# A change to a kernel

A Trainium2 kernel in Tile for eight cores. Each change is traced through the code before it is run; then its result is given, and at the end why.

## The inputs

From the reference program:

~~~python
kernel_name = 'mk_macaron_d2_jaxref_r8_d865b0'
~~~

The reference program's inputs, by name, type and shape, before any split over the cores:

~~~text
L0_attn_x: bfloat16 [8, 256, 128]
L0_attn_Wq: bfloat16 [128, 128]
L0_attn_Wk: bfloat16 [128, 128]
L0_attn_Wv: bfloat16 [128, 128]
L0_attn_Wo: bfloat16 [128, 128]
L0_attn_Wbeta: bfloat16 [16, 128]
L0_attn_rms_weight: bfloat16 [128]
L0_ffn_gate_w: bfloat16 [8, 128]
L0_ffn_gate_b: bfloat16 [8]
L0_ffn_w1: bfloat16 [8, 128, 512]
L0_ffn_b1: bfloat16 [8, 512]
L0_ffn_w2: bfloat16 [8, 512, 128]
L0_ffn_b2: bfloat16 [8, 128]
L1_attn_w_qkv: bfloat16 [128, 384]
L1_attn_w_out: bfloat16 [128, 128]
L1_attn_b_out: bfloat16 [128]
L1_attn_gamma: bfloat16 [128]
L1_attn_beta: bfloat16 [128]
L1_ffn_Wg: bfloat16 [128, 8]
L1_ffn_W1: bfloat16 [8, 128, 256]
L1_ffn_W2: bfloat16 [8, 256, 128]
~~~

## The kernel

This version passes the check below. Parts that the changes do not touch are left out, as marked.

~~~python
import ml_dtypes
import numpy as np
from concourse import bass, mybir
F32 = mybir.dt.float32
BF = mybir.dt.bfloat16
A = mybir.AluOpType
AF = mybir.ActivationFunctionType
AX = mybir.AxisListType
NC8 = [list(range(8))]
def input_shard_spec():
    return {"L0_attn_x": (("core_a", "core_b", "hbm"), None, None)}
def kernel(tc, ins, outs):
    nc = tc.nc
    V, S, G, PE = nc.vector, nc.scalar, nc.gpsimd, nc.tensor
    cand = np.array([-1, -2, -3, -4, -6, -8, -11, -14, -18, -22, -27, -32, -38, -44, -50, -58], dtype=np.float64)
    t0 = np.tile((2.0 ** cand[::-1]), 8).astype(np.float32)
    tab = np.zeros((128, 20), np.float64)
    tab[:, 0] = t0
    edges = np.concatenate([[0.0], 2.0 ** cand[::-1], [1.0]])
    c1 = np.tile(np.arange(1, 17), 8)
    for r in range(1, 6):
        tab[:, 3 + r] = c1 * 16.0 ** -r
# ... lines 23 to 31 left out
    maskd_c = np.tile(np.kron(-np.eye(8), np.ones((8, 1))), (2, 1))
# ... lines 33 to 42 left out
    with ExitStack() as st:
# ... lines 44 to 47 left out
        py = st.enter_context(tc.psum_pool(name="py", bufs=1))
        pm = st.enter_context(tc.psum_pool(name="pm", bufs=1))
        dp = st.enter_context(tc.tile_pool(name="dram", bufs=1, space=bass.MemoryType.DRAM))
        def ct(shape, dt, name):
            return cp.tile(shape, dt, name=name)
# ... lines 53 to 70 left out
        for q in range(4):
# ... lines 72 to 74 left out
            if q == 0:
                nc.sync.dma_start(out=b2[:], in_=ins["L0_ffn_b2"][:, :])
        wraw = ct([128, 4, 128], BF, "wraw")
        for i, n in enumerate(["Wq", "Wk", "Wv", "Wo"]):
            nc.sync.dma_start(out=wraw[:, i, :], in_=ins["L0_attn_" + n][:, :])
        wbr = ct([16, 128], BF, "wbr")
        nc.sync.dma_start(out=wbr[:], in_=ins["L0_attn_Wbeta"][:, :])
        rmsw = ct([32, 4], BF, "rmsw")
        nc.gpsimd.dma_start(out=rmsw[:], in_=ins["L0_attn_rms_weight"][:].rearrange("(g p) -> p g", p=32))
# ... lines 84 to 86 left out
        Wg = ct([128, 8], BF, "Wg")
        nc.sync.dma_start(out=Wg[:], in_=ins["L1_ffn_Wg"][:, :])
        wqkv = ct([128, 16, 24], BF, "wqkv")
        nc.sync.dma_start(out=wqkv[:], in_=ins["L1_attn_w_qkv"][:, :].rearrange("d (n c) -> d n c", n=16))
        wout = ct([128, 128], BF, "wout")
        nc.sync.dma_start(out=wout[:], in_=ins["L1_attn_w_out"][:, :])
        def bc(name, key):
            r = ct([128, 128], BF, name)
            nc.gpsimd.dma_start(out=r[:], in_=ins[key][:].partition_broadcast(128))
            return r
        bout = bc("bout", "L1_attn_b_out")
        gam = bc("gam", "L1_attn_gamma")
        bet = bc("bet", "L1_attn_beta")
        ident = ct([128, 128], BF, "ident")
        V.tensor_copy(ident[:], identf)
        blkb = ct([128, 128], BF, "blkb")
        trib = ct([128, 128], BF, "trib")
        ones = ct([128, 128], F32, "ones")
        V.memset(ones[:], 1.0)
        cnt = [0]
        def mt(shape, dt=F32, tag="m"):
            cnt[0] += 1
            return pm.tile(shape, dt, name=f"pm{cnt[0]}", tag=tag)
        def at(shape, dt, tag):
            cnt[0] += 1
            return cur[0].tile(shape, dt, name=f"a_{tag}_{cnt[0]}", tag="a_" + tag)
        def hps(shape, dt):
            cnt[0] += 1
            return ph.tile(shape, dt, name=f"hx{cnt[0]}", tag="h")
        def pyt(i, shape, dt):
            cnt[0] += 1
            return py.tile(shape, dt, name=f"pyx{cnt[0]}", offset=2048 * i)
        def py2(shape, dt, tag):
            cnt[0] += 1
            k_ = py2i[0] % 2
            py2i[0] += 1
            return py.tile(shape, dt, name=f"pz{cnt[0]}", offset=4096 * k_)
        py2i = [0]
        cur = [None]
        def wt(shape, dt, tag):
            cnt[0] += 1
            return wp.tile(shape, dt, name=f"{tag}_{cnt[0]}", tag=tag)
        gwT = ct([128, 8], F32, "gwT")
        p = mt([128, 8], BF)
        PE.transpose(p[:], gwr[:], ident[:8, :8])
        V.tensor_copy(gwT[:], p[:])
        b1T = ct([128, 32], F32, "b1T")
        p = mt([128, 32], BF)
        PE.transpose(p[:], b1r[:], ident[:32, :32])
        V.tensor_copy(b1T[:], p[:])
        x = ct([128, 2, 128], F32, "x")
        V.tensor_copy(x[:], xin[:])
        eps5 = ct([128, 1], F32, "eps5")
        V.memset(eps5[:], 1e-5)
        eps6 = ct([128, 1], F32, "eps6")
        V.memset(eps6[:], 1e-6 * 2.0 ** -40)
        def rsqrt(dst, src, eps):
            if eps is None:
                S.activation(out=dst, in_=src, func=AF.Ln)
            else:
                S.activation(out=dst, in_=src, func=AF.Ln, bias=eps5[:, 0:1])
            S.activation(out=dst, in_=dst, func=AF.Exp, scale=-0.5)
        def stats(src):
            mv, rs = [], []
            for T in range(2):
                stt = wt([128, 6], F32, f"bnst{T}")
                m_ = wt([128, 2], F32, f"bnmv{T}")
                V.bn_stats(out=stt[:], in_=src[:, T, :])
                V.bn_aggr(out=m_[:], in_=stt[:])
                mv.append(m_)
            for T in range(2):
                r_ = wt([128, 1], F32, f"bnrs{T}")
                S.activation(out=r_[:], in_=mv[T][:, 1:2], func=AF.Ln, bias=eps5[:, 0:1])
                rs.append(r_)
            for T in range(2):
                S.activation(out=rs[T][:], in_=rs[T][:], func=AF.Exp, scale=-0.5)
            return mv, rs
        wz = ct([128, 512], BF, "wz")
        V.memset(wz[:], 1.0)
        def warm_pe(n):
            if n:
                p = mt([128, 512], F32)
                for _ in range(n):
                    PE.matmul(p[:], lhsT=wz[:, 0:128], rhs=wz[:], start=True, stop=True)
        def ln_T(src, want_f32=True, warm=0):
            xn = wt([128, 2, 128], F32, "xn")
            mv, rs = stats(src)
            warm_pe(warm)
            ps = []
            for T in range(2):
                V.tensor_scalar(out=xn[:, T, :], in0=src[:, T, :], scalar1=mv[T][:, 0:1], scalar2=rs[T][:, 0:1],
                                op0=A.subtract, op1=A.mult)
                p = hps([128, 128], F32)
                PE.transpose(p[:], xn[:, T, :], identf)
                ps.append(p)
            xT = wt([128, 256], BF, "xT")
            if not want_f32:
                V.tensor_copy(xT[:, 0:128], ps[0][:])
                S.copy(xT[:, 128:256], ps[1][:])
                return xn, xT, None
            xTf = wt([128, 256], F32, "xTf")
            V.tensor_copy(xTf[:, 0:128], ps[0][:])
            S.copy(xTf[:, 128:256], ps[1][:])
            V.tensor_copy(xT[:, 128:256], ps[1][:])
            S.copy(xT[:, 0:128], ps[0][:])
            return xn, xT, xTf
        def logits(xTf, gT):
            lp = mt([128, 2, 8], F32)
            for T in range(2):
                PE.matmul(lp[:, T, :], lhsT=xTf[:, T * 128:(T + 1) * 128], rhs=gT[:], start=True, stop=True)
            return lp
        def softmax(lg, extra=None):
            s8 = wt([128, 2, 8], F32, "s8")
            ls = wt([128, 2, 8], F32, "ls")
            sm = wt([128, 2], F32, "sm")
            ex = wt([128, 2, 8], F32, "ex")
            rc = wt([128, 2], F32, "rc")
            for T in range(2):
                V.max(out=s8[:, T, :], in_=lg[:, T, :])
            V.tensor_tensor(out=ls[:], in0=lg[:], in1=s8[:, :, 0:1].broadcast_to([128, 2, 8]), op=A.subtract)
            S.activation(out=ex[:], in_=ls[:], func=AF.Exp)
            if extra:
                extra(s8)
            V.tensor_reduce(out=sm[:], in_=ex[:], axis=AX.X, op=A.add)
            V.reciprocal(rc[:], sm[:])
            return s8, ex, rc
        def hid_mm(xT, Wa, e, c2, bank=None):
            cnt[0] += 1
            hp = hps([128, 2, 256], F32) if bank is None else mt([128, 2, 256], F32) if bank < 0 else pyt(bank, [128, 2, 256], F32)
            for i in range(2):
                c = c2 * 2 + i
                PE.matmul(hp[:, i, :], lhsT=Wa[:, e, c * 128:(c + 1) * 128], rhs=xT[:], start=True, stop=True)
            return hp
        def hid_act(hp, e, c2, bias, k):
            cnt[0] += 1
            hs = w2p.tile([128, 2, 256], BF, name=f"hs{cnt[0]}", tag="hs")
# ... lines 223 to 232 left out
        def ffn0(warm, hook=None):
            xn, xT, xTf = ln_T(x, warm=warm)
            lp = logits(xTf, gwT)
            bk = lambda k: (None, None, None, 2, 3)[k % 5]
            hp = {k: hid_mm(xT, w1, k // 2, k % 2, bk(k)) for k in range(5)}
            hs = {0: hid_act(hp[0], 0, 0, b1T, 0)}
            lg = wt([128, 2, 8], F32, "lg")
            V.tensor_tensor(out=lg[:], in0=lp[:], in1=gb[:].unsqueeze(1).broadcast_to([128, 2, 8]), op=A.add)
            mk = wt([128, 2, 8], F32, "mk")
            g = wt([128, 2, 8], F32, "g")
            def extra(s8):
                V.tensor_tensor(out=mk[:], in0=lg[:], in1=s8[:, :, 1:2].broadcast_to([128, 2, 8]), op=A.is_ge)
                hs[1] = hid_act(hp[1], 0, 1, b1T, 1)
            s8, ex, rc = softmax(lg, extra)
            V.tensor_tensor(out=mk[:], in0=mk[:], in1=ex[:], op=A.mult)
            V.scalar_tensor_tensor(out=g[:], in0=mk[:], scalar=0.5, in1=rc[:].unsqueeze(2).broadcast_to([128, 2, 8]), op0=A.mult, op1=A.mult)
            for k in range(2, 5):
                hs[k] = hid_act(hp[k], k // 2, k % 2, b1T, k)
            for e in range(8):
                y = pyt(e % 2, [128, 2, 128], F32)
                for T in range(2):
                    for c in range(4):
                        PE.matmul(y[:, T, :], lhsT=hs[2 * e + c // 2][:, c % 2, T * 128:(T + 1) * 128], rhs=w2[:, e, c, :],
                                  start=(c == 0), stop=(c == 3))
                for T in range(2):
                    V.scalar_tensor_tensor(out=x[:, T, :], in0=y[:, T, :], scalar=g[:, T, e:e + 1],
                                           in1=x[:, T, :], op0=A.mult, op1=A.add)
                for k in (2 * e + 5, 2 * e + 6):
                    if k < 16:
                        hp[k] = hid_mm(xT, w1, k // 2, k % 2, bk(k))
                        hs[k] = hid_act(hp[k], k // 2, k % 2, b1T, k)
                if e == 2:
                    gT = wt([8, 256], BF, "gT")
                    p = mt([8, 256], F32)
                    for T in range(2):
                        PE.transpose(p[:, T * 128:(T + 1) * 128], g[:, T, :], identf)
                    V.tensor_copy(gT[:], p[:])
                if e == 5:
                    bp = mt([128, 2, 128], F32)
                    for T in range(2):
                        PE.matmul(bp[:, T, :], lhsT=gT[:, T * 128:(T + 1) * 128], rhs=b2[:], start=True, stop=True)
                    V.tensor_tensor(out=x[:], in0=x[:], in1=bp[:], op=A.add)
                if e == 5 and hook:
                    hook()
        def ffn1(dst):
            xn, xT, xTf = ln_T(x, warm=8)
            lp = logits(xTf, WgT)
            hp = {e: hid_mm(xT, W1, e, 0, 2 if e == 3 else None) for e in range(4)}
            s8, ex, rc = softmax(lp)
            wrm = pyt(1, [128, 512], F32)
            def dummies(n):
                for _ in range(n):
                    PE.matmul(wrm[:], lhsT=wz[:, 0:128], rhs=wz[:], start=True, stop=True)
            dummies(2)
            prep = wt([128, 2, 8, 16], F32, "prep")
            rcb = rc[:].unsqueeze(2).broadcast_to([128, 2, 8])
            for T in range(2):
                V.tensor_tensor(out=prep[:, T], in0=ex[:, T].unsqueeze(2).broadcast_to([128, 8, 16]),
                                in1=rc[:, T:T + 1].unsqueeze(2).broadcast_to([128, 8, 16]), op=A.mult)
            cnt[0] += 1
            mine = cur[0].tile([128, 256], F32, name=f"mine{cnt[0]}", tag=f"mine{cnt[0]}")
            every = cur[0].tile([128, 8, 256], F32, name=f"every{cnt[0]}", tag=f"every{cnt[0]}")
            for T in range(2):
                p = mt([128, 128], F32) if T else pyt(3, [128, 128], F32)
                PE.transpose(p[:], prep[:, T].rearrange("p a b -> p (a b)"), identf)
                V.tensor_copy(mine[:, T * 128:T * 128 + 128], p[:])
            dummies(2)
            with tc.collective(replica_groups=NC8, shared_outs=[every[:]], sems=1) as cc:
                (recv,) = cc.sems
                cc.remote_dma_broadcast_einops(every[:], mine[:], remote_sem=recv, repeat="R p f -> S p R f")
                cc.wait_inc(recv, 16, acquire=[every[:]])
            pr = wt([128, 2, 8], F32, "pr")
            V.tensor_tensor(out=pr[:], in0=ex[:], in1=rcb, op=A.mult)
            prs = wt([128, 2, 8], F32, "prs")
            V.tensor_scalar(out=prs[:], in0=pr[:], scalar1=float(2.0 ** 60), scalar2=None, op0=A.mult)
            prh = wt([128, 2, 8], F32, "prh")
            V.tensor_scalar(out=prh[:], in0=pr[:], scalar1=0.5, scalar2=None, op0=A.mult)
            ysb = at([128, 8, 2, 128], BF, "ysb")
            hs = {e: hid_act(hp[e], e, 0, None, 0) for e in range(4)}
            ys = []
            for e in range(8):
                if e % 2 == 0:
                    y = pyt(e // 2, [128, 2, 2, 128], F32)
                    ys.append(y)
                if e + 4 < 8:
                    hp[e + 4] = hid_mm(xT, W1, e + 4, 0, -1 if e == 0 else None)
                    hs[e + 4] = hid_act(hp[e + 4], e + 4, 0, None, 0)
                for T in range(2):
                    for c in range(2):
                        PE.matmul(y[:, e % 2, T, :], lhsT=hs[e][:, c, T * 128:(T + 1) * 128], rhs=W2[:, e, c, :],
                                  start=(c == 0), stop=(c == 1))
                if e in (1, 3):
                    V.tensor_copy(ysb[:, e - 1:e + 1], y[:])
            NV = 1072
            NA = 2048 - NV
            ev = every[:].rearrange("p a b -> p (a b)")
            ge = at([128, NV], BF, "ge")
            ga = at([128, NA], BF, "ga")
            tD = tA = tabs[:, 0:1]
            rrs = []
            for rnd in range(6):
                cn = wt([128, 1], F32, f"cn{rnd % 2}")
                ca = wt([128, 1], F32, f"ca{rnd % 2}")
                S.activation(out=ga[:], in_=ev[:, NV:], func=AF.Sign, scale=-1.0, bias=tA, accum_out=ca[:])
                if rnd in (1, 2):
                    S.copy(ysb[:, 2 * rnd + 2:2 * rnd + 4], ys[rnd + 1][:])
                warm_pe(4)
                V.tensor_scalar(out=ge[:], in0=ev[:, :NV], scalar1=tD, scalar2=NA / 2.0 - 255.5,
                                op0=A.is_ge, op1=A.add, accum_out=cn[:])
                rr = wt([128, 1], BF if 0 < rnd < 5 else F32, f"rr{rnd}")
                if 0 < rnd < 5:
                    pd, pa = pyt(rnd % 2, [128, 1], F32), hps([128, 1], F32)
                    for t_ in (pd, pa):
                        PE.matmul(t_[:], lhsT=identf, rhs=B_[:, rnd:rnd + 1], start=True, stop=False, skip_group_check=True)
                        for q in range(1, rnd):
                            PE.matmul(t_[:], lhsT=bls[q - 1][:], rhs=rrs[q][:], start=False, stop=False, skip_group_check=True)
                V.scalar_tensor_tensor(out=rr[:], in0=ca[:], scalar=0.5, in1=cn[:], op0=A.mult, op1=A.is_le)
                rrs.append(rr)
                if rnd == 0:
                    rf = wt([128, 2], F32, "rf")
                    V.tensor_scalar(out=rf[:], in0=tabs[:, 2:4], scalar1=rr[:, 0:1], scalar2=None, op0=A.mult)
                    cpn = pyt(0, [128, 2], F32)
                    PE.matmul(cpn[:], lhsT=blks, rhs=rf[:], start=True, stop=True)
                    w_ = wt([128, 1], BF, "w_")
                    V.tensor_scalar(out=w_[:], in0=cpn[:, 1:2], scalar1=float(2.0 ** -58), scalar2=None, op0=A.add)
                    lo0 = wt([128, 1], F32, "lo0")
                    V.tensor_copy(lo0[:], cpn[:, 0:1])
                    thr1 = wt([128, 1], F32, "thr1")
                    V.scalar_tensor_tensor(out=thr1[:], in0=tabs[:, 4:5], scalar=w_[:, 0:1], in1=lo0[:], op0=A.mult, op1=A.add)
                    tD = tA = thr1[:, 0:1]
                    w32 = wt([128, 1], F32, "w32")
                    G.tensor_copy(w32[:], w_[:])
                    bls = [wt([128, 128], BF, f"bls{q}") for q in range(4)]
                    B_ = wt([128, 5], F32, "B_")
                    ds = wt([128, 2], F32, "ds")
                    for q in range(4):
                        G.tensor_scalar(out=bls[q][:], in0=blkb[:], scalar1=w32[:, 0:1], scalar2=16.0 ** -(q + 1), op0=A.mult, op1=A.mult)
                        if q == 0:
                            G.tensor_scalar(out=B_[:], in0=tabs[:, 4:9], scalar1=w32[:, 0:1], scalar2=lo0[:, 0:1], op0=A.mult, op1=A.add)
                        if q == 1:
                            G.tensor_scalar(out=ds[:], in0=tabs[:, 9:11], scalar1=w32[:, 0:1], scalar2=None, op0=A.mult)
                elif rnd < 5:
                    for t_ in (pd, pa):
                        PE.matmul(t_[:], lhsT=bls[rnd - 1][:], rhs=rr[:], start=False, stop=True, skip_group_check=True)
                    tS = wt([128, 1], F32, f"tS{rnd % 2}")
                    S.copy(tS[:], pa[:])
                    tD, tA = pd[:, 0:1], tS[:, 0:1]
                else:
                    lo16 = wt([128, 1], F32, "lo16")
                    S.activation(out=lo16[:], in_=tA, func=AF.Identity, scale=1.0 / 16.0, bias=ds[:, 1:2])
                    S.preload_act_table_set("natural_log_exp_and_others")
            V.scalar_tensor_tensor(out=lo16[:], in0=rr[:], scalar=ds[:, 0:1], in1=lo16[:], op0=A.mult, op1=A.add)
            lob = wt([128, 8], F32, "lob")
            V.tensor_scalar(out=lob[:], in0=picks, scalar1=lo16[:, 0:1], scalar2=None, op0=A.mult)
            tp = mt([128, 8], F32)
            PE.matmul(tp[:], lhsT=ones[:], rhs=lob[:], start=True, stop=True)
            f = wt([128, 2, 8], F32, "f")
            V.tensor_tensor(out=f[:], in0=pr[:], in1=tp[:].unsqueeze(1).broadcast_to([128, 2, 8]), op=A.is_ge)
            V.scalar_tensor_tensor(out=f[:], in0=f[:], scalar=float(2.0 ** -100), in1=prs[:], op0=A.max, op1=A.mult)
            mx = wt([128, 2], F32, "mx")
            V.tensor_reduce(out=mx[:], in_=f[:], axis=AX.X, op=A.max)
            g = wt([128, 2, 8], F32, "g")
            for T in range(2):
                V.scalar_tensor_tensor(out=g[:, T, :], in0=f[:, T, :], scalar=mx[:, T:T + 1], in1=prh[:, T, :], op0=A.is_ge, op1=A.mult)
            dg = at([128, 2, 8, 128], BF, "dg")
            for T in range(2):
                yo = mt([128, 128], F32) if T else hps([128, 128], F32)
                for e in range(8):
                    if e == 6 or (e == 7 and T == 0):
                        G.tensor_tensor(out=dg[:, T, e], in0=ident[:], in1=g[:, T, e:e + 1].broadcast_to([128, 128]), op=A.mult)
                    elif e in (2, 5, 7):
                        S.activation(out=dg[:, T, e], in_=ident[:], func=AF.Copy, scale=g[:, T, e:e + 1])
                    else:
                        V.tensor_scalar(out=dg[:, T, e], in0=ident[:], scalar1=g[:, T, e:e + 1], scalar2=None, op0=A.mult)
                    PE.matmul(yo[:], lhsT=dg[:, T, e], rhs=ysb[:, e, T, :], start=(e == 0), stop=(e == 7))
                if T == 0:
                    yo0 = yo
            V.tensor_tensor(out=dst[:, 0], in0=x[:, 0], in1=yo0[:], op=A.add)
            V.tensor_tensor(out=dst[:, 1], in0=x[:, 1], in1=yo[:], op=A.add)
        def silu_from(ps, out):
            th = wt([128, 2, 128], F32, "th")
            S.activation(out=th[:], in_=ps, func=AF.Exp, scale=-1.0)
            V.tensor_scalar(out=th[:], in0=th[:], scalar1=1.0, scalar2=None, op0=A.add)
            V.reciprocal(th[:], th[:])
            V.tensor_tensor(out=out, in0=th[:], in1=ps, op=A.mult)
        def attn0():
            xn, xT, _ = ln_T(x, False)
            xTb = xT[:].rearrange("p (a j t) -> p t a j", a=2, t=4)
            zp = [pyt(hh, [128, 4, 128], F32) for hh in range(2)]
            for t in range(8):
                for g in range(4):
                    PE.matmul(zp[t // 4][32 * g:32 * g + 32, t % 4, 0:100], lhsT=xTb[:, t // 2, t % 2], rhs=Wcat[:, g, :],
                              start=True, stop=True, tile_position=(0, 32 * g))
            H = [slice(0, 4), slice(4, 8)]
            ek = at([128, 8, 36], F32, "ek")
            sgk = at([128, 8, 36], F32, "sgk")
            sgv = at([128, 8, 32], F32, "sgv")
            zq = at([128, 8, 32], F32, "zq")
            sbt = at([128, 8, 4], F32, "sbt")
# ... lines 432 to 467 left out
            for s_ in range(7):
                n_ = 7 - s_
                o_ = off[s_]
                V.tensor_copy(kgt[:, :, o_:o_ + n_], kb[:, :, s_ + 1:8])
                (S.copy if s_ < 5 else V.tensor_copy)(kgs[:, :, o_:o_ + n_], kb[:, :, s_:s_ + 1].broadcast_to([128, 32, n_]))
            K = at([128, 8, 4, 8], F32, "K")
            V.tensor_tensor(out=K[:], in0=kv4, in1=nr[:].unsqueeze(3).broadcast_to([128, 8, 4, 8]), op=A.mult)
            Vv = at([128, 8, 4, 8], F32, "Vv")
            for hh in range(2):
                V.tensor_tensor(out=Vv[:, H[hh]].rearrange("p t n h -> p t (n h)"), in0=sgv[:, H[hh]], in1=zp[hh][:, :, 68:100], op=A.mult)
                S.copy(zq[:, H[hh]], zp[hh][:, :, 36:68])
            BK = at([128, 8, 4, 8], F32, "BK")
            G.tensor_tensor(out=BK[:], in0=K[:], in1=sgk[:, :, 32:36].unsqueeze(3).broadcast_to([128, 8, 4, 8]), op=A.mult)
            R = at([128, 8, 4, 8], F32, "R")
            S.copy(R[:], Vv[:])
            z1 = at([128, 7, 4, 8], F32, "z1")
            z2 = at([128, 7, 4, 8], F32, "z2")
# ... lines 485 to 497 left out
            KT = [at([128, 8, 128], BF, f"KT{i}") for i in range(2)]
            for i, src in enumerate((kgt, kgs)):
                p = hps([128, 8, 128], BF)
                for h in range(8):
                    PE.transpose(p[:, h, :], src[:, 4 * h:4 * h + 4, :].rearrange("p n r -> p (n r)"), ident[:])
                S.copy(KT[i][:], p[:])
            Stf = at([128, 4, 32, 64], BF, "Csb")[:].rearrange("p g j c -> p (g j c)")[:, 0:24 * 128].rearrange("p (i x) -> p i x", x=128)
            def st_chunk(q):
                i0, i1 = 8 * q, min(8 * q + 8, 28)
                p = pyt(q, [128, 8, 128], BF)
                for i in range(i0, i1):
                    PE.transpose(p[:, i - i0, :], Sm[:, i].rearrange("p n c -> p (n c)"), ident[:])
                if q < 3:
                    S.copy(Stf[:, i0:i1], p[:])
                for nl in range(4):
                    o_ = 32 * nl
# ... lines 514 to 516 left out
                    else:
                        S.copy(dst, p[o_:o_ + 32, 0:i1 - i0])
            GtT = Gt[:].rearrange("p n r -> p r n")
            for s_ in range(1, 7):
# ... lines 521 to 537 left out
            def rep_bk(ts):
                for t in ts:
                    S.copy(BKr[:, t], BK[:, t].unsqueeze(3).broadcast_to([128, 4, 8, 8]))
            rep_bk(range(4))
            Qh = at([128, 8, 4, 8], BF, "Qh")
# ... lines 543 to 549 left out
            for h in range(1, 8):
                S.copy(Qh[:, h, :, 0:h], Qh[:, 0:h, :, h].rearrange("p h n -> p n h"))
            QT = at([32, 8, 128], BF, "QT")
            p = hps([32, 8, 128], BF)
            for h in range(8):
                PE.transpose(p[:, h, :], Qh[:, h].rearrange("p n d -> p (n d)"), ident[:])
            S.copy(QT[:], p[:])
            KK = at([128, 8, 8, 128], BF, "KK")
            for h in range(8):
# ... lines 559 to 562 left out
            def c_chunk(q):
                jc, gh = q // 2, q % 2
                cp = pyt(q % 4, [128, 2, 4, 64], F32)
                for gl in range(2):
                    for jl in range(4):
                        x_ = (2 * gh + gl) * 32 + jc * 4 + jl
                        PE.matmul(cp[:, gl, jl, :], lhsT=St[:, :, x_], rhs=KKv[:, :, x_], start=True, stop=True)
                (S.copy if q % 2 == 0 or q < 5 else V.tensor_copy)(Csb[:, 2 * gh:2 * gh + 2, jc * 4:jc * 4 + 4, :], cp[:])
            Qx = at([128, 4, 8, 32, 2], BF, "Qx")
            QTv = QT[:].rearrange("p h (a b j) -> p b h a j", a=2, b=2)
            for nl in range(4):
                p = hps([128, 16, 32], F32)
                for b_ in range(2):
                    PE.matmul(p[64 * b_:64 * b_ + 64], lhsT=rq_t[:, nl, :], rhs=QTv[:, b_], start=True, stop=True, tile_position=(0, 64 * b_))
                S.copy(Qx[:, nl].rearrange("p h j a -> p h a j"), p[:].rearrange("p (h a) j -> p h a j", a=2))
            rep_bk(range(4, 8))
            Rb = at([128, 8, 4, 8], BF, "Rb")
            S.copy(Rb[:], R[:])
            SQc = [at([128, 8, 4, 8, 8], BF, f"SQ{i}") for i in range(2)]
            def build_sq(jc, ds, eng=V):
                for d in ds:
                    o_ = SQc[jc % 2][:, d].rearrange("p n h j -> p (n h) j")
                    i_ = Qx[:].rearrange("p n h j a -> p (n h) (j a)")[:, :, jc * 8:jc * 8 + 8]
                    if eng is S:
                        S.activation(out=o_, in_=i_, func=AF.Copy, scale=maskd[:, d:d + 1])
                    else:
                        V.tensor_scalar(out=o_, in0=i_, scalar1=maskd[:, d:d + 1], scalar2=None, op0=A.mult)
# ... lines 590 to 608 left out
            SEQ = {2: (0,), 6: (1,), 8: (2,), 14: (4,), 15: (5,), 18: (6,), 19: (7,)}
            SEQ[22] = (8,)
            def q_act(j):
                for i in SEQ.get(j, ()):
                    q_op(i)
# ... lines 614 to 642 left out
            M = Ms[0]
            pT = at([128, 4, 2, 32], F32, "pT")
            sth = at([128, 4, 2, 2, 32], BF, "sth")
            G.memset(sth[:], 0.0)
            cc_ = hps([128, 4, 2, 2], F32)
            Psb = [at([128, 4, 8, 64], BF, f"Psb{i}") for i in range(2)]
            pps = {}
            def build_q(jc, nls):
                SQv = SQc[jc % 2][:].rearrange("p d n h j -> p n (h j) d")
                for nl in nls:
                    pps[jc, nl] = pyt(nl, [128, 8, 4, 2, 8], F32)
                    PE.matmul(pps[jc, nl][:].rearrange("p h j a d -> p (h j a) d"), lhsT=ident[:], rhs=SQv[:, nl],
                              start=True, stop=False, skip_group_check=True)
            def build_p(jc):
                for jl in range(4):
                    for g in range(4):
                        o_ = 64 * (g % 2)
                        x_ = g * 32 + jc * 4 + jl
                        for nl in range(4):
                            PE.matmul(pps[jc, nl][o_:o_ + 64, :, jl, g // 2, :], lhsT=Cx[32 * nl:32 * nl + 32, x_, :],
                                      rhs=KKv[32 * nl:32 * nl + 32, :, x_], start=False, stop=(jl == 3 and g >= 2),
                                      tile_position=(32 * nl, o_), skip_group_check=True)
            def evac(jc, nls, eng):
                for nl in nls:
                    dst = Psb[jc % 2][:, nl].rearrange("p a (h d) -> p a h d", d=8)
                    src = pps[jc, nl][:].rearrange("p h j a d -> p (j a) h d")
                    if eng is S:
                        S.copy(dst, src)
                    else:
                        V.tensor_copy(dst, src)
            def chain_mm(j):
                P_ = Psb[(j // 4) % 2]
                for nl in range(4):
                    PE.matmul(cc_[:, nl].rearrange("p a b -> p (a b)"), lhsT=P_[:, nl, 2 * (j % 4):2 * (j % 4) + 2, :].rearrange("p a c -> p (a c)"), rhs=sth[:, nl, :, :, j],
                              start=(j == 1 and nl == 0), stop=True, skip_group_check=True)
            def chain_add(j):
                for a_ in range(2):
                    for b_ in range(2):
                        i_, o_ = slice(64 * a_, 64 * a_ + 64), slice(64 * b_, 64 * b_ + 64)
                        V.tensor_tensor(out=sth[o_, :, a_, b_, j + 1], in0=cc_[i_, :, a_, b_], in1=pT[i_, :, b_, j], op=A.add)
# ... lines 683 to 686 left out
            evac(0, (2, 3), V)
            p = mt([128, 4, 2, 32], F32)
            for nl in range(4):
                for t in range(8):
                    for a_ in range(2):
                        PE.matmul(p[64 * a_:64 * a_ + 64, nl], lhsT=Pd[:, t, nl].rearrange("p h d -> p (h d)"), rhs=triv[:, a_],
                                  start=(t == 0), stop=(t == 7), tile_position=(0, 64 * a_), skip_group_check=True)
            V.tensor_copy(pT[:], p[:])
            for a_ in range(2):
                for b_ in range(2):
                    V.tensor_copy(sth[64 * b_:64 * b_ + 64, :, a_, b_, 1], pT[64 * a_:64 * a_ + 64, :, b_, 0])
            warm = mt([128, 512], F32)
            for jc in range(8):
                for jl in range(4):
# ... lines 701 to 703 left out
                    if jc < 7:
# ... lines 705 to 708 left out
                        elif jl == 2:
                            for _ in range(2):
                                PE.matmul(warm[:], lhsT=ident[:], rhs=KK[:, 0, 0:4, :], start=True, stop=True)
                        elif jc < 6:
                            build_q(jc + 2, (0, 1))
                    if 0 < j < 31:
                        chain_add(j)
                    q_act(j)
                    if jc < 7 and jl == 1:
                        evac(jc + 1, range(4), S)
                    if jc < 6 and jl < 3:
                        build_sq(jc + 2, range(0 if jc == 0 and jl == 0 else 2 * jl + 2, 2 * jl + 4))
                    if jc < 5 and jl == 3:
                        build_sq(jc + 3, (0, 1))
            mps = hps([128, 4, 64], F32)
            for nl in range(4):
                for g in range(4):
                    PE.matmul(mps[32 * g:32 * g + 32, nl, :], lhsT=sth[:, nl, g // 2, g % 2, :], rhs=ident2[:], start=True, stop=True, tile_position=(0, 32 * g))
            V.tensor_copy(M[:].rearrange("p h n d -> p n h d"), mps[:].rearrange("p n (h d) -> p n h d", d=8))
            prep_wo()
            op = [hps([32, 4, 128], F32), hps([32, 4, 128], F32)]
            r_ = at([128, 4, 8], BF, "r_")
            to = at([128, 8, 4, 8], BF, "to")
            OT = [at([32, 4, 32, 4], BF, f"OT{T}") for T in range(2)]
            OS = [at([32, 4, 32, 4], BF, f"OS{T}") for T in range(2)]
            rms = at([128, 2], F32, "rms")
            p2 = [pyt(T, [128, 128], F32) for T in range(2)]
            pss = [pyt(2 + T, [128, 1], F32) for T in range(2)]
            wrm = mt([128, 512], F32)
            def tail_pe(T):
                for g in range(4):
                    PE.matmul(pss[T][:], lhsT=OS[T][:, g].rearrange("p j t -> p (j t)"), rhs=wz[0:32, 0:1], start=(g == 0), stop=(g == 3))
                for g in range(4):
                    PE.matmul(p2[T][:], lhsT=OT[T][:, g].rearrange("p j t -> p (j t)"), rhs=woT[:, g, :], start=(g == 0), stop=(g == 3))
            def tail(T):
                S.activation(out=rms[:, T:T + 1], in_=pss[T][:], func=AF.Ln, scale=2.0 ** -47, bias=eps6[:, 0:1])
                S.activation(out=rms[:, T:T + 1], in_=rms[:, T:T + 1], func=AF.Exp, scale=-0.5)
                V.scalar_tensor_tensor(out=x[:, T], in0=p2[T][:], scalar=rms[:, T:T + 1], in1=x[:, T], op0=A.mult, op1=A.add)
            def out_t(t, tq):
                o_ = op[t % 2][:, t // 2]
                for a_ in range(8):
                    PE.matmul(o_, lhsT=tq[:, a_].rearrange("p n d -> p (n d)"), rhs=ident[:], start=(a_ == 0), stop=(a_ == 7))
                if t < 7:
                    PE.matmul(wrm[:], lhsT=ident[:], rhs=KK[:, 0, 0:4, :], start=True, stop=True)
                S.copy(OT[t % 2][:, :, :, t // 2].rearrange("p g j -> p (g j)"), o_)
                S.activation(out=OS[t % 2][:, :, :, t // 2].rearrange("p g j -> p (g j)"), in_=o_, func=AF.Square)
            with nc.allow_low_precision("the state at a block's start is bf16 already"):
# ... lines 756 to 775 left out
                for _ in range(2):
                    PE.matmul(wrm[:], lhsT=ident[:], rhs=KK[:, 0, 0:4, :], start=True, stop=True)
                tail(0)
                tail_pe(1)
            tail(1)
        def attn1():
# ... lines 782 to 787 left out
            for gr in range(4):
                p = hps([128, 2, 256], F32) if gr < 3 else pyt(2, [128, 2, 256], F32)
                for i, w in enumerate((wqp, wkp)):
                    PE.matmul(p[:, i], lhsT=w[:, gr].rearrange("p a b -> p (a b)"), rhs=xT[:], start=True, stop=True)
                (V.tensor_copy if gr % 2 else S.copy)(qk[:, gr], p[:])
            va = wt([128, 2, 16, 9], BF, "va")
            G.memset(va[:], 1.0)
            p = mt([128, 2, 16, 8], F32)
            for T in range(2):
                PE.matmul(p[:, T].rearrange("p a b -> p (a b)"), lhsT=xT[:, T * 128:(T + 1) * 128],
                          rhs=wv[:].rearrange("p a b -> p (a b)"), start=True, stop=True)
            V.tensor_copy(va[:, :, :, 0:8], p[:])
            oav = [pyt(T, [128, 16, 9], F32) for T in range(2)]
            wsb = {}
            def score(n):
                gr, sl = n // 4, n % 4
                sp = hps([128, 2, 256], F32) if n % 6 < 3 else mt([128, 2, 256], F32) if n % 6 == 3 else pyt(n % 6 - 2, [128, 2, 256], F32)
                for kt in range(2):
                    PE.matmul(sp[:, kt, :], lhsT=qk[32 * sl:32 * sl + 32, gr, 1, kt * 128:(kt + 1) * 128],
                              rhs=qk[32 * sl:32 * sl + 32, gr, 0, :], start=True, stop=True, tile_position=(32 * sl, 0))
                cnt[0] += 1
                w_ = wsb[n] = w2p.tile([128, 2, 256], BF, name=f"ws{cnt[0]}", tag="hs")
                if n % 2 == 0 or n == 7:
                    S.activation(out=w_[:], in_=sp[:], func=AF.Relu, scale=float(8 ** -0.5))
                else:
                    V.tensor_scalar(out=w_[:], in0=sp[:], scalar1=float(8 ** -0.5), scalar2=0.0, op0=A.mult, op1=A.max)
            def av(n):
                for T in range(2):
                    for kt in range(2):
                        PE.matmul(oav[T][:, n, :], lhsT=wsb[n][:, kt, T * 128:(T + 1) * 128], rhs=va[:, kt, n, :],
                                  start=(kt == 0), stop=(kt == 1))
            for n in range(6):
                score(n)
            for n in range(0, 16, 3):
                for m in range(n, min(n + 3, 16)):
                    av(m)
                for m in range(n + 6, min(n + 9, 16)):
                    score(m)
            ob = wt([128, 2, 16, 8], BF, "ob1")
            y = wt([128, 2, 128], F32, "yy")
            oT = wt([128, 256], BF, "oT")
            rds = [wt([128, 16], F32, f"rd{T}") for T in range(2)]
            for T in range(2):
                V.tensor_scalar(out=rds[T][:], in0=oav[T][:, :, 8], scalar1=1e-6, scalar2=None, op0=A.add)
            for T in range(2):
                V.reciprocal(rds[T][:], rds[T][:])
            for T in range(2):
                V.tensor_tensor(out=ob[:, T], in0=oav[T][:, :, 0:8], in1=rds[T][:].unsqueeze(2).broadcast_to([128, 16, 8]), op=A.mult)
                p = hps([128, 128], BF)
                PE.transpose(p[:], ob[:, T].rearrange("p a b -> p (a b)"), ident[:])
                (S.copy if T else V.tensor_copy)(oT[:, T * 128:T * 128 + 128], p[:])
            for T in range(2):
                p2 = mt([128, 128], F32) if T else hps([128, 128], F32)
                PE.matmul(p2[:], lhsT=oT[:, T * 128:(T + 1) * 128], rhs=wout[:], start=True, stop=True)
                V.tensor_tensor(out=y[:, T], in0=xnb[:, T], in1=p2[:], op=A.add)
            mv, rs = stats(y)
            for T in range(2):
                V.scalar_tensor_tensor(out=y[:, T], in0=y[:, T], scalar=mv[T][:, 0:1], in1=gam[:], op0=A.subtract, op1=A.mult)
                V.scalar_tensor_tensor(out=x[:, T], in0=y[:, T], scalar=rs[T][:, 0:1], in1=xb[:, T], op0=A.mult, op1=A.add)
        MS = mybir.EngineType
        Wcat = ct([128, 4, 100], BF, "Wcat")
        woT = ct([32, 4, 128], BF, "woT")
        def prep_w():
            for i, c0 in ((1, 0), (0, 36), (2, 68)):
                p = mt([128, 128], BF)
                PE.transpose(p[:], wraw[:, i, :], ident[:])
                S.copy(Wcat[:, :, c0:c0 + 32], p[:].rearrange("p (g c) -> p g c", g=4))
            p = mt([128, 16], BF)
            PE.transpose(p[:], wbr[:], ident[:16, :16])
            S.copy(Wcat[:, :, 32:36], p[:].rearrange("p (g c) -> p g c", g=4))
        with tc.manual_schedule(engines={MS.PE, MS.DVE, MS.Activation}):
            ffn0(0, prep_w)
        def prep_wo():
            p = mt([32, 4, 128], BF)
            for g in range(4):
                PE.transpose(p[:, g, :], wraw[:, 3, 32 * g:32 * g + 32], ident[:])
            for g in range(4):
                S.activation(out=woT[:, g], in_=p[:, g], func=AF.Copy, scale=rmsf[:, g:g + 1])
        rmsf = ct([32, 4], F32, "rmsf")
        G.tensor_scalar(out=rmsf[:], in0=rmsw[:], scalar1=2.0 ** -20, scalar2=None, op0=A.mult)
        ident2 = ct([128, 64], BF, "ident2")
        G.tensor_tensor(out=ident2[:], in0=ident[:, 0:64], in1=ident[:, 64:128], op=A.add)
        Sm = ct([128, 28, 4, 32], BF, "Sm")
        G.memset(Sm[:], 0.0)
        for nl in range(4):
            G.memset(Sm[:].rearrange("p a n b -> p (a n b)")[:, nl * 32:nl * 32 + 27 * 129 + 1:129], 1.0)
        St = ct([128, 128, 128], BF, "St")
        G.memset(St[:], 0.0)
        kgt, kgs = [ct([128, 32, 32], BF, n) for n in ("kgt", "kgs")]
        for t_ in (kgt, kgs):
            G.memset(t_[:, :, 28:32], 0.0)
        G.tensor_copy(blkb[:], blks)
        G.tensor_copy(trib[:], tri_t)
        WgT = ct([128, 8], F32, "WgT")
        G.tensor_copy(WgT[:], Wg[:])
        wqp = ct([128, 4, 4, 32], BF, "wqp")
        wkp = ct([128, 4, 4, 32], BF, "wkp")
        wv = ct([128, 16, 8], BF, "wv")
        G.memset(wqp[:], 0.0)
        G.memset(wkp[:], 0.0)
        wv4 = wqkv[:].rearrange("d (a b) c -> d a b c", a=4)
        G.tensor_copy(wqp[:, :, :, 0:8], wv4[:, :, :, 0:8])
        G.tensor_copy(wkp[:, :, :, 0:8], wv4[:, :, :, 8:16])
        G.tensor_copy(wv[:], wqkv[:, :, 16:24])
        with tc.sbuf_pool(name="a0", bufs=1) as cur[0]:
            with tc.manual_schedule(engines={MS.PE, MS.DVE, MS.Activation, MS.Pool}):
                attn0()
                ffn0(7)
        cur[0] = st.enter_context(tc.tile_pool(name="f1", bufs=1, reuse_waits="tile"))
        W1 = cur[0].tile([128, 8, 256], BF, name="W1")
        nc.sync.dma_start(out=W1[:], in_=ins["L1_ffn_W1"][:, :, :].rearrange("e d h -> d e h"))
        W2 = cur[0].tile([128, 8, 2, 128], BF, name="W2")
        nc.sync.dma_start(out=W2[:], in_=ins["L1_ffn_W2"][:, :, :].rearrange("e (c p) o -> p e c o", p=128))
        fin = ct([128, 2, 128], BF, "fin")
# ... lines 902 to 913 left out
~~~

## The check

Each version is built for the chip and then run in the instruction-level simulator with its race detector on. The run must end, and the outputs must be finite and agree with the reference within bounds. A version can fail by a data race, a semaphore race, a deadlock, NaN or inf, wrong values, a read of memory that it has not written, or a refusal by the build. The simulator fills memory that was never written with NaN and refuses most reads of bytes that still belong to an earlier tile. Tile gives a tile its slot at its first write; tiles of one tag take their slots in the order in which the code first writes them, while other ready work may be reordered; a deadlock over slots is found when the kernel is built. The race detector takes semaphore waits and drains, with what follows from them, as order. Queue order serves between TensorE's matmuls and transposes, except in the row-tile case below; on another engine it does not order a compute instruction's write after an earlier compute instruction's read, whatever the distance. It also counts as data races, when nothing orders them, two engines on one PSUM bank and 32-partition quadrant, reads included; two matmuls from different row tiles of one tiling mode into one bank and quadrant; and two Pool instructions in which different Q7 cores both read or both write the same 16 partitions, the cores being counted from each operand's start partition. A wait on an engine's compute instruction covers its earlier compute instructions. Most reads of SBUF or PSUM bytes last written under another tensor's name are refused, padding included.

## Change 1, to the kernel above

~~~diff
--- before.py
+++ after.py
@@ -126,6 +126,11 @@
         def wt(shape, dt, tag):
             cnt[0] += 1
             return wp.tile(shape, dt, name=f"{tag}_{cnt[0]}", tag=tag)
+        wz = ct([128, 512], BF, "wz")
+        V.memset(wz[:], 1.0)
+        p = mt([128, 512], F32)
+        for _ in range(5):
+            PE.matmul(p[:], lhsT=wz[:, 0:128], rhs=wz[:], start=True, stop=True)
         gwT = ct([128, 8], F32, "gwT")
         p = mt([128, 8], BF)
         PE.transpose(p[:], gwr[:], ident[:8, :8])
@@ -161,13 +166,13 @@
             for T in range(2):
                 S.activation(out=rs[T][:], in_=rs[T][:], func=AF.Exp, scale=-0.5)
             return mv, rs
-        wz = ct([128, 512], BF, "wz")
-        V.memset(wz[:], 1.0)
-        def warm_pe(n):
+        def warm_pe(n, half=0):
             if n:
                 p = mt([128, 512], F32)
                 for _ in range(n):
                     PE.matmul(p[:], lhsT=wz[:, 0:128], rhs=wz[:], start=True, stop=True)
+                if half:
+                    PE.matmul(p[:, 0:256], lhsT=wz[:, 0:128], rhs=wz[:, 0:256], start=True, stop=True)
         def ln_T(src, want_f32=True, warm=0):
             xn = wt([128, 2, 128], F32, "xn")
             mv, rs = stats(src)
@@ -272,7 +277,7 @@
                     for T in range(2):
                         PE.matmul(bp[:, T, :], lhsT=gT[:, T * 128:(T + 1) * 128], rhs=b2[:], start=True, stop=True)
                     V.tensor_tensor(out=x[:], in0=x[:], in1=bp[:], op=A.add)
-                if e == 5 and hook:
+                if e == 7 and hook:
                     hook()
         def ffn1(dst):
             xn, xT, xTf = ln_T(x, warm=8)
@@ -336,7 +341,7 @@
                 S.activation(out=ga[:], in_=ev[:, NV:], func=AF.Sign, scale=-1.0, bias=tA, accum_out=ca[:])
                 if rnd in (1, 2):
                     S.copy(ysb[:, 2 * rnd + 2:2 * rnd + 4], ys[rnd + 1][:])
-                warm_pe(4)
+                warm_pe(3, 1)
                 V.tensor_scalar(out=ge[:], in0=ev[:, :NV], scalar1=tD, scalar2=NA / 2.0 - 255.5,
                                 op0=A.is_ge, op1=A.add, accum_out=cn[:])
                 rr = wt([128, 1], BF if 0 < rnd < 5 else F32, f"rr{rnd}")
@@ -386,6 +391,8 @@
             V.tensor_scalar(out=lob[:], in0=picks, scalar1=lo16[:, 0:1], scalar2=None, op0=A.mult)
             tp = mt([128, 8], F32)
             PE.matmul(tp[:], lhsT=ones[:], rhs=lob[:], start=True, stop=True)
+            wrm = pyt(1, [128, 512], F32)
+            dummies(3)
             f = wt([128, 2, 8], F32, "f")
             V.tensor_tensor(out=f[:], in0=pr[:], in1=tp[:].unsqueeze(1).broadcast_to([128, 2, 8]), op=A.is_ge)
             V.scalar_tensor_tensor(out=f[:], in0=f[:], scalar=float(2.0 ** -100), in1=prs[:], op0=A.max, op1=A.mult)
@@ -848,15 +855,16 @@
         Wcat = ct([128, 4, 100], BF, "Wcat")
         woT = ct([32, 4, 128], BF, "woT")
         def prep_w():
+            p = hps([128, 3, 128], BF)
+            pb = hps([128, 16], BF)
+            for i in range(3):
+                PE.transpose(p[:, i], wraw[:, i, :], ident[:])
+            PE.transpose(pb[:], wbr[:], ident[:16, :16])
             for i, c0 in ((1, 0), (0, 36), (2, 68)):
-                p = mt([128, 128], BF)
-                PE.transpose(p[:], wraw[:, i, :], ident[:])
-                S.copy(Wcat[:, :, c0:c0 + 32], p[:].rearrange("p (g c) -> p g c", g=4))
-            p = mt([128, 16], BF)
-            PE.transpose(p[:], wbr[:], ident[:16, :16])
-            S.copy(Wcat[:, :, 32:36], p[:].rearrange("p (g c) -> p g c", g=4))
+                S.copy(Wcat[:, :, c0:c0 + 32], p[:, i].rearrange("p (g c) -> p g c", g=4))
+            S.copy(Wcat[:, :, 32:36], pb[:].rearrange("p (g c) -> p g c", g=4))
         with tc.manual_schedule(engines={MS.PE, MS.DVE, MS.Activation}):
-            ffn0(0, prep_w)
+            ffn0(3, prep_w)
         def prep_wo():
             p = mt([32, 4, 128], BF)
             for g in range(4):
~~~

### Trace

1. Hunks in order.
   - Hunk 1: `wz` is allocated and memset earlier. A new `mt([128, 512], F32)` tile (2048 B, one bank, pool pm, tag "m") takes five matmuls before the `gwT` transpose.
   - Hunk 2: the old `wz` lines go. `warm_pe` gains `half`, one extra matmul into `p[:, 0:256]`.
   - Hunk 3: the hook in `ffn0` fires at e == 7 instead of e == 5.
   - Hunk 4: `warm_pe(4)` becomes `warm_pe(3, 1)` in the six rounds of `ffn1`.
   - Hunk 5: `wrm` is rebound to a new `pyt(1, ...)` tile (py, byte offset 2048), followed by `dummies(3)`.
   - Hunk 6: `prep_w` uses two `hps` tiles (pool ph, tag "h") in place of four `mt` tiles, with all transposes first and then four copies. `ffn0(0, prep_w)` becomes `ffn0(3, prep_w)`.

2. Hunk 1, names and bytes. Is `wz` written before it is read? `V.memset(wz[:], 1.0)` covers all 512 columns, and the matmuls read `wz[:, 0:128]` and `wz[:]`. The producer is VectorE and the reader TensorE, on one tile name, so the read-after-write dependency is tracked. `mt`, `ct` and `cnt` are defined above the new lines. The old `ct(..., "wz")` is removed, so the name is allocated once and SBUF does not grow.

3. Hunk 1, PSUM. The output is 512 fp32 = 2048 B, exactly one bank, legal for one matmul. Nobody reads this tile. The next "m" tile is `mt([128, 8], BF)`, written by `PE.transpose(p[:], gwr[:], ...)`. Its predecessor's only accessors are TensorE matmuls, at the full-array tile position, so TensorE order covers the write-after-write. `V.tensor_copy(gwT[:], p[:])` reads exactly the 8 columns the transpose wrote under the new name. Could the set `has_written` bits make the transpose add? The Trainium skill's PSUM page states that a transpose of 2-byte elements never accumulates: it overwrites. Eight elements from the tile start are four whole words. No stale byte is read.

4. Hunks 2 and 4. With n = 3 and half = 1: three writes of columns 0..511, then one of 0..255, each with `start=True, stop=True`. The moving operand `wz[:, 0:256]` gives 256 columns, matching the output. The tile is again never read. In round 0 the previous "m" tile is `hp[4]`, made by `hid_mm(..., -1)` and consumed by `hid_act(hp[4], ...)`, emitted in the e == 0 pass before the rounds; the body of `hid_act` is partly left out, but its call and argument are unchanged. In rounds 1 to 5 the predecessor is the last round's warm tile, touched by TensorE alone. After round 5, `tp = mt([128, 8], F32)` follows on TensorE. No new wait cycle arises. The call with default `half=0` in `ln_T` behaves as earlier.

5. Hunk 5, which tile does `dummies` write? It is a closure of `ffn1` over `wrm`, and the new assignment stands in `ffn1` itself, so the call writes the new tile rather than the old one whose bytes `ys[1]` and `pd` have since taken. A stale-tile write therefore does not occur.

6. Hunk 5, who else uses bank 1 of py? The users in order are: the old `wrm` (two `dummies(2)`), `ys[1]` (e = 2, 3), then `pd` in rounds 1 and 3 through `pyt(rnd % 2, ...)`. Round 2 and round 4 put `pd` in bank 0.
   - `ys[1]` is read by `V.tensor_copy(ysb[:, e - 1:e + 1], y[:])` at e == 3.
   - Round 1's `pd` is read by VectorE as `tD` in round 2; round 3's `pd` as `tD` in round 4.
   - Round 5 reads round 4's `pd`, which is bank 0.
   
   So at the new write, the last reader of bank 1 is the round 4 `V.tensor_scalar(out=ge[:], ... scalar1=tD ...)`. Is that reader certain to be finished? TensorE's preceding `tp` matmul needs `lob`, which needs `lo16`, which needs `rr` of round 5, later on VectorE than the round 4 read. A wait on an engine's compute instruction covers its earlier compute instructions, and the new tile's own slot wait also names that reader.

7. Hunk 5, deadlock and collisions. The readers that the new tile waits for are all emitted earlier, and none of them depends on the new matmuls. During `dummies(3)` VectorE reads `tp` in pm's bank, while TensorE writes py's bank 1: different banks. Later users of bank 1, such as `oav[1]` or the next `ffn1`, start with TensorE writes, and the tile has no reader to release it late. The lines 902 to 913 that call `ffn1` are left out; nothing in this step needs them.

8. Hunk 3 and hunk 6, slots of "h". The number of "h" buffers stands in a left-out line. In `ffn0`, `bk` gives `hps` to k % 5 in {0, 1, 2}. The last tiles are k = 10, 11, 12 and 15; k = 15 is made at e = 5 (2·5 + 5 = 15; 16 is skipped). Each gets `hid_act` immediately after its matmuls. At e == 7 no undrained "h" tile remains from the code's view. The two new tiles need at most two slots live together. Would one buffer hang here, since `pb` is written before `p` is copied? In `ffn0`, `hp` 0, 1 and 2 are all written by TensorE before `hid_act(hp[0], ...)` is emitted, yet those readers sit on other engines, so that alone proves nothing. `attn0` settles it: `op = [hps(...), hps(...)]` is filled alternately by `out_t` and both halves stay live up to the final copies, so at least two slots exist. Even with one, `S.copy` of `p` sits on another queue and needs only the `p` transposes.

9. Hunk 6, contents. `p` is 3·128·2 = 768 B, `pb` 32 B; each tile takes its own bank. Transposes write `p[:, 0]`, `p[:, 1]`, `p[:, 2]` from the same `wraw[:, i, :]`. The copies pair (1, 0), (0, 36), (2, 68) with `p[:, i]`, the same mapping as earlier; `pb` fills 32:36 with g = 4, c = 4. Together columns 0..99 of `Wcat` are written. Each 128-element run is even and starts at byte 0, 256 or 512, so the pairs fill whole words. A transpose clears bits of the bank, not data, so `p[:, 0]` survives the later two. ScalarE reads of `p` follow all three transposes; while TensorE writes `pb` it is in another bank. bf16 output matches the bf16 input, and ScalarE may read bf16 in PSUM.

10. Hunk 3, timing of `Wcat`. Its reader is `rhs=Wcat[:, g, :]` in `attn0`, emitted after `ffn0`, so the tracked dependency orders it. The second `ffn0(7)` passes no hook, and `if e == 7 and hook` is then false.

11. `ffn0(3, prep_w)`. `warm_pe(3)` adds an "m" tile after `stats`; its slot waits for `V.tensor_copy(b1T[:], p[:])`, emitted earlier. `lp` then takes the slot after TensorE-only accesses. `ffn0(7)` already follows the same shape with its own tiles, and the dependencies here are closed by those lines.

12. Weighing. No numeric value changes: warm results are never read, and `Wcat` receives the same columns. The riskiest new access is `dummies(3)` on py bank 1, closed by the round parity: its last reader is round 4's `ge` instruction, ahead of `tp`'s inputs. Next is `prep_w` on "h", closed by the last hidden tile being k = 15 at e = 5. The forecast is a pass.

Verdict before the run: it passes the check (chance of passing: 90 in 100).

### Result

The version passed the check.

## Why change 1 passed

A near version deadlocked:

~~~text
concourse.bass_interp.DeadlockException: Deadlock detected!
Tile pyx387_2671 (needed by I-2677, InstMatmult from kernel.py::327) is waiting for a slot of tag 'offset=2048 bytes=2048 bufs=1 align_bytes=32' of pool 'py' (bufs=1); all of that tag's slots are held by pyx367_2615.
If the tiles on a line above must be live at the same time, raise bufs= for their tag or give some of them another tag.
If tiles on the same bytes must be live at the same time, give one of them other bytes, for example with offset= or a larger ring window.
Core 0, ins I-2678, InstMatmult from kernel.py::327 deadlocked waiting for instruction I-2677, InstMatmult from kernel.py::327 to start in instruction I-2678
[cut]
~~~

From that version to this one:

~~~diff
--- before.py
+++ after.py
@@ -392,4 +392,5 @@
             tp = mt([128, 8], F32)
             PE.matmul(tp[:], lhsT=ones[:], rhs=lob[:], start=True, stop=True)
+            wrm = pyt(1, [128, 512], F32)
             dummies(3)
             f = wt([128, 2, 8], F32, "f")
~~~

The easiest place to break was `dummies(3)` after `tp`. `dummies` is a closure over `wrm`, so the added `wrm = pyt(1, [128, 512], F32)` makes it write a fresh tile in bank 1 of `py`. The first `wrm` then has no access after the second `dummies(2)` and can be released before `ys[1]` is first written at e = 2.

The near version lacks only that line, so `dummies(3)` still writes the first `wrm` and keeps it alive. Its message says `pyx387_2671`, at offset 2048, waits for a slot held by `pyx367_2615`. The tiles are `ys[1]` and the first `wrm`: kernel.py::327 counts to the `y` matmul, whose tile at offset 2048 is `ys[1]`, the only tile printed at that offset earlier in `ffn1` is the first `wrm`, and the name counter advances 20 from `wrm` to `ys[1]` if each `hid_act` counts once (part of its body is left out). The `y` matmul waits for a release that needs `dummies(3)`, which stands later in TensorE's scheduled order. I-2678 then waits on I-2677.

The rule is the message's: a tile waits while another holds its tag's only slot (bufs=1).

In the passing version the new tile waits only on earlier work. Bank 1's last reader is round 4's `ge` instruction, which precedes the inputs of `tp` on VectorE.

On a chip. No chip run of this version is shown, and a pass in the simulator leaves that open.

The trace in hindsight. The forecast was right. Steps 5 and 6 decided it: step 5 saw that the closure writes the rebound `wrm`, and step 6 traced bank 1 through `ys[1]`, round 1's and round 3's `pd`. Step 5 closed only a stale-tile write, though; it did not see that without the new line the first `wrm` would stay live and block `ys[1]`, which the near run shows. Step 7 asked about deadlock only for the new tile: its own wait and the later users of its bank. Step 8 inferred a left-out buffer count for tag "h" from `op`, arguing that one slot would also do, and step 4 rested on a partly left-out `hid_act`; the pass settles both for this version in the simulator.

To carry over. When a late call is added, where `tc.manual_schedule` fixes TensorE's order, to a closure that writes a captured PSUM tile, check whether another tile with the same single slot is first written between the captured tile's earlier use and that call; if so, give the call a freshly allocated tile, as here, or use a cure that the message names, such as other bytes for one of the tiles.
